# A change to a kernel

A Trainium2 kernel in raw Bass. Each change is traced through the code before it is run; then its result is given, and at the end why.

## The inputs

From the reference program:

~~~python
kernel_name = 'mk_decoder_postln_d1_seqx_r8_180b69'
~~~

The reference program's inputs, by name, type and shape:

~~~text
x: float32 [4, 256, 256]
ctx_2048: float32 [4, 256, 256]
L0_attn_W_K: float32 [16, 128, 256]
L0_attn_W_Q: float32 [16, 128, 256]
L0_attn_W_V: float32 [16, 128, 256]
L0_attn_W_O: float32 [256, 2048]
L0_xattn_q_w: float32 [256, 256]
L0_xattn_q_b: float32 [256]
L0_xattn_k_w: float32 [256, 256]
L0_xattn_k_b: float32 [256]
L0_xattn_v_w: float32 [256, 256]
L0_xattn_v_b: float32 [256]
L0_xattn_k_img_w: float32 [256, 256]
L0_xattn_k_img_b: float32 [256]
L0_xattn_v_img_w: float32 [256, 256]
L0_xattn_v_img_b: float32 [256]
L0_xattn_o_w: float32 [256, 256]
L0_xattn_o_b: float32 [256]
L0_xattn_norm_q_w: float32 [256]
L0_xattn_norm_k_w: float32 [256]
L0_xattn_norm_k_img_w: float32 [256]
L0_ffn_gate_w: float32 [256, 8]
L0_ffn_gate_b: float32 [8]
L0_ffn_w1: float32 [8, 256, 1024]
L0_ffn_b1: float32 [8, 1024]
L0_ffn_w2: float32 [8, 1024, 256]
L0_ffn_b2: float32 [8, 256]
~~~

## The kernel

This version passes the check below. Parts that the changes do not touch are left out, as marked.

~~~python
import concourse.bass as bass
from concourse import mybir
from contextlib import ExitStack
def build_decoder_layer(nc, xT_d, x_d, w_attn_d, ctxT_d, w_x_d, qb_d, kb_d, vb_d, ob_d, nq_d, nk_d,
                        gate_w_d, gate_b_d, w1_d, b1_d, w2_d, b2_d, xs_d, ys_d, out_d):
    f32 = mybir.dt.float32
    f32r = mybir.dt.float32r
    bf16 = mybir.dt.bfloat16
    u32 = mybir.dt.uint32
    i32 = mybir.dt.int32
    ALU = mybir.AluOpType
    ACT = mybir.ActivationFunctionType
    AX = mybir.AxisListType
    P = 128
    D = 256
    DC = D // P
    B = x_d.shape[1] // 2
    TT = x_d.shape[1]
    N = TT * P
    S = N // B
    PAIRS = w_attn_d.shape[0]
    H = 2 * PAIRS
    DH = P
    STEPS = H * B
    XH = 16
    XD = D // XH
    ITEMS = XH * B
    E = w1_d.shape[0]
    F = w1_d.shape[3]
    FC = F // P
    SCALE = float(DH) ** -0.5
    XSCALE = float(XD) ** -0.5
    MASKED = 1e10 * SCALE
    LN_EPS = 1e-5
    RMS_EPS = 1e-6
    PART = 512
# ... lines 37 to 40 left out
    EARLY = 2
    ctx = ExitStack()
    with ctx:
# ... lines 44 to 68 left out
        ctxT = sb(ctx, "ctxT", [P, DC, N])
        w_x = sb(ctx, "w_x", [P, 4, DC, D])
        rows_bc = sb(ctx, "rows_bc", [P, 5, D])
        vb_col = sb(ctx, "vb_col", [P, DC])
        w1 = [sb(ctx, f"w1_{i}", [P, DC, F]) for i in range(2)]
        w2 = [sb(ctx, f"w2_{i}", [P, FC, D]) for i in range(2)]
        b1 = sb(ctx, "b1", [P, E, FC])
        gate_w = sb(ctx, "gate_w", [P, DC, E])
# ... lines 77 to 89 left out
        before = sb(ctx, "before", [P, P], bf16)
# ... lines 91 to 106 left out
        xT_raw = sb(s1, "xT_raw", [P, DC, N])
        xT_hi = sb(s1, "xT_hi", [P, DC, N], f32r)
        xT_lo = sb(s1, "xT_lo", [P, DC, N], f32r)
        w_raw = sb(s1, "w_raw", [P, 4, PART])
        wqk_hi = [sb(s1, f"wqk_hi{i}", [P, PART], f32r) for i in range(2)]
        wqk_lo = [sb(s1, f"wqk_lo{i}", [P, PART], f32r) for i in range(2)]
        wv_hi = sb(s1, "wv_hi", [P, PART], f32r)
        wv_lo = sb(s1, "wv_lo", [P, PART], f32r)
# ... lines 115 to 118 left out
        V = sb(s1, "V", [P, TT, 2 * DH])
# ... lines 120 to 131 left out
        xT1 = sb(s2, "xT1", [P, DC, N])
# ... lines 133 to 137 left out
        xz = [sb(s2, f"xz{i}", [P, DC, S]) for i in range(2)]
# ... lines 139 to 163 left out
        xgT = sb(s3, "xgT", [P, DC, P])
        xg_s = sb(s3, "xg_s", [P, EARLY, D])
        w2_hi1 = sb(s3, "w2_hi1", [P, FC, D], f32r)
        w2_lo1 = sb(s3, "w2_lo1", [P, FC, D], f32r)
        ys = sb(s3, "ys", [P, D])
        w2_hi, w2_lo = (w2_hi0, w2_hi1), (w2_lo0, w2_lo1)
        s3.close()
        bank = [ctx.enter_context(nc.psum_tensor(f"bank{i}", [P, 512], f32)) for i in range(8)]
        ps_qk = bank[0:2]
        ps_s = bank[2:4]
        ps_t = bank[4]
        ps_v = bank[5]
        ps_o = bank[6]
        ps_z = bank[7]
        ps_stack = bank[0:2]
        ps_xt = bank[6:8]
        ps_pv = bank[4]
        ps_m = bank[4]
        ps_zt = bank[5]
        ps_rank = bank[2]
# ... lines 184 to 190 stand in the diff
            x1_ready xt_done xt_evac
            xk_done xv_done k_ready k_ss v_ready q_done q_ready q_ss
            pool_step krs_ready stats_ready rstd_ready weights_ready ln_stats ln_rstd qrs_ready kst_ready qst_ready stk_done stk_evac_act stk_evac_dve const_ready padded v_ones
            xs_done xmax_ready xm_done xm_evac xm_in xst_done xexp_done xpv_done z_evac zt_done z_ready zb_done xz_evac
            xo_done xbias_ready xo_added ln_sums
            x2_ready x2t_done x2t_evac g_in g_done sub_ready gexp_done sel_ready rank_done slots_ready cum_ready
            xs_written xgs_in w_in0 w_in1 b2_in xg_in xgt_done xgt_ready h_done h_gelu h_hi_ready h_split w2_hi_ready w2_split y_done y_evac y_stored
            ylo_in yhi_in0 yhi_in1 yhi_in2 yhi_in3 yhi_in4 yhi_in5 yhi_in6 yhi_in7 var_ready root_ready factors_ready out_ready out_written""".split()
        s = {n: sem(n) for n in names}
        block = ctx.enter_context(nc.Block())
        def pairs_loop(eng, body):
            body(0, first_pair=True)
            with eng.Fori(1, PAIRS - 1) as p:
                body(p)
            body(PAIRS - 1, last_pair=True)
        ROUNDS = [(0, TT - 4), (TT - 4, TT - 2), (TT - 2, TT)]
        H_PARTS = (0, 3, 6)
# ... lines 208 to 216 left out
        def is_last(p):
            return isinstance(p, int) and p == PAIRS - 1
# ... lines 219 to 226 left out
        def z_needed(p, t):
            return 8 * p + (3, 4, 7, 8)[t // 2] if is_last(p) else 8 * p + 5 + t // 2
        def stack_parts(u, normed):
            k = u // 2 % 2
            parts = (stack_k, stack_q)[k][u % 2]
            if k == 1:
                hi = parts[:, :, 0:2 * XD].rearrange("p h (a d) -> p h a d", a=2)
                lo = parts[:, :, 2 * XD:3 * XD]
            else:
                hi = parts[:, :, :].rearrange("p h (a c d) -> p h a c d", a=2, c=2)[:, :, :, 0, :]
                lo = parts[:, :, XD:2 * XD]
            one = normed[:, :].rearrange("p (h d) -> p h d", h=XH)
            two = one.unsqueeze(2).to_broadcast([P, XH, 2, XD])
            return hi, lo, parts[:, :, 0:XD].bitcast(f32), one, two
        def head_rows(h):
            return slice(h % 2 * 4 * XD, (h % 2 + 1) * 4 * XD)
# ... lines 243 to 250 stand in the diff
            sp.dma_start(w_raw[:, 3, :], w_attn_d[0, :, 3, :]).then_inc(s["wo_in"], 16)
            sp.dma_start(acc[:, :, :], x_d).then_inc(s["acc_in"], 16)
            sp.wait_ge(s["wqk_split"], 1)
            sp.dma_start(w_raw[:, 0, :], w_attn_d[1, :, 0, :]).then_inc(s["wqk_in0"], 16)
            sp.wait_ge(s["wv_split"], 1)
            sp.dma_start(w_raw[:, 2, :], w_attn_d[1, :, 2, :]).then_inc(s["wv_in"], 16)
            sp.wait_ge(s["wqk_split"], 2)
            sp.dma_start(w_raw[:, 1, :], w_attn_d[1, :, 1, :]).then_inc(s["wqk_in1"], 16)
            sp.dma_start(ctxT[:, :, :], ctxT_d).then_inc(s["misc_in"], 16)
            sp.dma_start(w_x[:, :, :, :], w_x_d).then_inc(s["misc_in"], 16)
            sp.dma_start(vb_col[:, :], vb_d).then_inc(s["misc_in"], 16)
            for n, row in enumerate((qb_d, kb_d, ob_d, nq_d, nk_d)):
                sp.dma_start(rows_bc[:, n, :], row.partition_broadcast(P)).then_inc(s["misc_in"], 16)
            sp.dma_start(gate_w[:, :, :], gate_w_d).then_inc(s["g_in"], 16)
            sp.dma_start(gate_b[:, :], gate_b_d.partition_broadcast(P)).then_inc(s["g_in"], 16)
            sp.dma_start(b1[:, :, :], b1_d).then_inc(s["g_in"], 16)
            sp.wait_ge(s["x0_written"], 1)
            def next_parts(p):
                sp.wait_ge(s["wqk_split"], 2 * p + 3)
                sp.dma_start(w_raw[:, 0, :], w_attn_d[bass.ds(p + 2, 1), :, 0, :]).then_inc(s["wqk_in0"], 16)
                sp.wait_ge(s["wv_split"], p + 2)
                sp.dma_start(w_raw[:, 2, :], w_attn_d[bass.ds(p + 2, 1), :, 2, :]).then_inc(s["wv_in"], 16)
                sp.wait_ge(s["wo_split"], p + 1)
                sp.dma_start(w_raw[:, 3, :], w_attn_d[bass.ds(p + 1, 1), :, 3, :]).then_inc(s["wo_in"], 16)
                sp.dma_start(xs_d[bass.ds(p * N, N), :].rearrange("(a b) d -> a (b d)", a=P),
                             w1[0][:, :, :].rearrange("p c f -> p (c f)")).then_inc(s["slots_zeroed"], 16)
                sp.dma_start(ys_d[bass.ds((p + 1) * N, N), :].rearrange("(a b) d -> a (b d)", a=P),
                             w1[0][:, :, :].rearrange("p c f -> p (c f)")).then_inc(s["slots_zeroed"], 16)
                sp.wait_ge(s["wqk_split"], 2 * p + 4)
                sp.dma_start(w_raw[:, 1, :], w_attn_d[bass.ds(p + 2, 1), :, 1, :]).then_inc(s["wqk_in1"], 16)
# ... lines 281 to 283 left out
            sp.dma_start(w_raw[:, 3, :], w_attn_d[PAIRS - 1, :, 3, :]).then_inc(s["wo_in"], 16)
            for d, e in [(xs_d, e) for e in range(PAIRS - 2, E)] + [(ys_d, e) for e in range(PAIRS - 1, E)]:
                sp.dma_start(d[e * N:(e + 1) * N, :].rearrange("(a b) d -> a (b d)", a=P),
                             w1[0][:, :, :].rearrange("p c f -> p (c f)")).then_inc(s["slots_zeroed"], 16)
            sp.wait_ge(s["slots_zeroed"], 16 * (2 * E - 1))
# ... lines 289 to 309 left out
            lo = EARLY
            for e in range(E):
                skip = sp.value_load(first_i[0:1, e:e + 1], min_val=0, max_val=N // P - 1) if e < EARLY else 0
                hi = sp.value_load(cum_i[0:1, e:e + 1], min_val=EARLY + 1, max_val=EARLY + 3 * E)
                with sp.Fori(lo, hi) as i:
                    sp.wait_ge(s["xgt_done"], i + 1)
                    row = nc.s_assert_within((i - lo + skip) * P + e * CAP, e * CAP, (e + 1) * CAP - P,
                                             skip_runtime_bounds_check_because="an expert has at most CAP tokens")
                    sp.dma_start(xg[:, :], xs_d[bass.ds(row, P), :]).then_inc(s["xg_in"], 16)
                lo = hi
            sp.wait_ge(s["xgt_done"], lo + 1)
# ... lines 321 to 326 left out
        def _(pool):
# ... lines 328 to 333 left out
            g.memset(ident[:, :], 0.0).then_inc(s["zeroed"], 1)
            g.memset(mask[:, :], 0.0).then_inc(s["zeroed"], 1)
            g.memset(before[:, :], 0.0).then_inc(s["zeroed"], 1)
            pool.wait_ge(s["zeroed"], 3)
            g.affine_select(out=ident[:, :], in_=ident[:, :], compare_op=ALU.not_equal, fill=1.0,
                            base=0, pattern=[[-1, P]], channel_multiplier=1).then_inc(s["ident_ready"], 1)
            for at in (0, 256):
                g.affine_select(out=mask[:, at:at + P], in_=mask[:, at:at + P], compare_op=ALU.is_ge,
                                fill=MASKED, base=0, pattern=[[-1, P]],
                                channel_multiplier=1).then_inc(s["mask_ready"], 1)
            g.affine_select(out=before[:, :], in_=before[:, :], compare_op=ALU.is_ge, fill=1.0,
                            base=0, pattern=[[-1, P]], channel_multiplier=1).then_inc(s["ident_ready"], 1)
            g.memset(ones_bf[:, :], 1.0).then_inc(s["ident_ready"], 1)
            g.memset(sel[:, TT, :], 0.0).then_inc(s["ident_ready"], 1)
            g.memset(zeros_e[:, :], 0.0).then_inc(s["ident_ready"], 1)
            g.iota(iota_e[:, :], pattern=[[1, E]], base=0, channel_multiplier=0,
# ... lines 350 to 355 stand in the diff
            for i in range(2):
                g.memset(stack_k[i][:, :, 3 * XD:4 * XD].bitcast(f32), 0.0).then_inc(s["padded"], 1)
            pool.wait_ge(s["padded"], B + 2)
            for b in range(B):
                g.memset(Vd[b][:, :, :, XD:XD + 1], 1.0).then_inc(s["v_ones"], 1)
            for i in range(2):
                g.memset(stack_k[i][:, :, 3 * XD:3 * XD + 1].bitcast(f32), 1.0).then_inc(s["const_ready"], 1)
            pool.wait_ge(s["x0_written"], 1)
            g.dma_start(ys_d[0:N, :].rearrange("(a b) d -> a (b d)", a=P),
                        w1[0][:, :, :].rearrange("p c f -> p (c f)")).then_inc(s["y_stored"], 16)
            def split(part, hi, lo, hi_sem, hi_count, done):
                pool.nop(nofuse=True)
                g.tensor_copy(hi[:, :], w_raw[:, part, :]).then_inc(hi_sem, 1)
                pool.wait_ge(hi_sem, hi_count)
                g.tensor_tensor(lo[:, :], w_raw[:, part, :], hi[:, :].bitcast(f32), ALU.subtract).then_inc(done, 1)
            def split_wo(p, first_pair=False):
                pool.wait_ge(s["wo_in"], 16 * p + 16)
                if not first_pair:
                    pool.wait_ge(s["o_done"], TT * p)
                split(3, wo_hi, wo_lo, s["wo_hi_ready"], p + 1, s["wo_split"])
            def split_parts(p, first_pair=False, last_pair=False):
                if last_pair:
                    split_wo(p)
                    return
                pool.wait_ge(s["wqk_in0"], 16 * p + 32)
                pool.wait_ge(s["qk_done"], 8 * p + 4)
                split(0, wqk_hi[0], wqk_lo[0], s["wqk_hi_ready"], 2 * p + 1, s["wqk_split"])
                pool.wait_ge(s["wv_in"], 16 * p + 32)
                pool.wait_ge(s["v_done"], TT * p + TT)
                split(2, wv_hi, wv_lo, s["wv_hi_ready"], p + 1, s["wv_split"])
                split_wo(p, first_pair)
# ... lines 387 to 394 stand in the diff
                pool_steps[0] += 1
                ins.then_inc(s["pool_step"], 1)
                pool.wait_ge(s["pool_step"], pool_steps[0])
            def stack_make(u):
                b, k, j = u // 4, u // 2 % 2, u % 2
                t = 2 * b + j
                src, r = ((k_tok, krs), (q_tok, qrs))[k]
                done = s[("kst_ready", "qst_ready")[k]]
                stepped(g.tensor_scalar(kn[:, :], src[:, t, :], r[:, t:t + 1], None, ALU.mult))
                stepped(g.tensor_tensor(kn[:, :], kn[:, :], rows_bc[:, 4 - k, :], ALU.mult))
                if u >= 4:
                    pool.wait_ge(s["stk_done"], 2 * u - 6)
                elif u == 0:
                    pool.wait_ge(s["const_ready"], 4)
                hi, lo, first_hi, one, two = stack_parts(u, kn)
                stepped(g.tensor_copy(hi, two))
                g.tensor_tensor(lo, one, first_hi, ALU.subtract).then_inc(done, 1)
                pool.wait_ge(done, t + 1)
# ... lines 413 to 425 left out
            def scatter(r):
                t0, t1 = ROUNDS[r]
                if r == 0:
                    pool.wait_ge(s["slots_zeroed"], 16 * (2 * E - 1))
# ... lines 430 to 472 left out
            lo = EARLY
            for e in range(E):
                skip = pool.value_load(first_i[0:1, e:e + 1], min_val=0, max_val=N // P - 1) if e < EARLY else 0
                hi = pool.value_load(cum_i[0:1, e:e + 1], min_val=EARLY + 1, max_val=EARLY + 3 * E)
                if e == E - 1:
                    pool.wait_ge(s["y_stored"], lo * 16 + 16)
                    pool.nop(nofuse=True)
                    for t in range(TT):
                        g.indirect_dma_start(y_lo[:, t, :], None, ys_d,
                                             bass.IndirectOffsetOnAxis(ap=slot_i[:, t, 0:1], axis=0))\
                            .then_inc(s["ylo_in"], 16)
                with pool.Fori(lo, hi) as i:
                    pool.wait_ge(s["y_evac"], i + 2)
                    row = nc.s_assert_within((i - lo + skip) * P + e * CAP, e * CAP, (e + 1) * CAP - P,
                                             skip_runtime_bounds_check_because="an expert has at most CAP tokens")
                    g.dma_start(ys_d[bass.ds(row, P), :], ys[:, :]).then_inc(s["y_stored"], 16)
                lo = hi
            pool.wait_ge(s["y_stored"], lo * 16 + 16)
            pool.nop(nofuse=True)
            for t in range(TT):
                g.indirect_dma_start(y_hi[:, t, :], None, ys_d,
# ... lines 494 to 499 stand in the diff
            return ps_s[t % 2][:, 0:D] if t < 4 else ps_v[:, t % 2 * D:t % 2 * D + D]
        def q_bank(b):
            return ps_t if b < 2 else ps_v
        def stack_reads(n):
            batch, m = n // 8, n % 8
            return (6 * batch + (m + 1 if m < 4 else 5 + (m - 4) // 2), 2 * batch + (0 if m < 5 else (m - 3) // 2))
        def on_act(n):
            return n % 8 < 4 or n % 2 == 0
        @block.tensor
        def _(pe):
            mm = nc.tensor.matmul
            def three(out, lh, ll, rh, rl, start, stop):
                mm(out, lh, rh, start=start, stop=False)
                mm(out, lh, rl, start=False, stop=False)
                return mm(out, ll, rh, start=False, stop=stop)
            def qk_unit(p, hh, u, fill=False):
                n = 8 * p + 4 * hh + u
                if u == 0:
                    pe.wait_ge(s["wqk_split"], 2 * p + hh + 1)
                if not (fill and u < 2):
# ... lines 520 to 536 stand in the diff
            def scores(p, st, first_pair):
                hh, b = head_of(p, st)
                pe.wait_ge(s["qk_evac"], 8 * p + 4 * hh + 2 * (b // 2) + 2)
                if not (first_pair and st < 2):
                    pe.wait_ge(s["s_masked"], 8 * p + st - 1)
                ps, q_, k_ = ps_s[st % 2], QT[hh], KT[hh]
                at = b * S
                mm(ps[:, 0:P], q_[:, at:at + P], k_[:, at:at + P], start=True, stop=True)
                mm(ps[:, P:P + S], q_[:, at + P:at + S], k_[:, at:at + S], start=True, stop=True)\
                    .then_inc(s["s_done"], 1)
            def transposes(i, buf, fill=False):
                pe.wait_ge(s["p_norm"], i + 1)
                if not fill:
                    pe.wait_ge(s["pt_evac"], i)
                for k in range(3):
                    last = nc.tensor.transpose(ps_t[:, k * P:(k + 1) * P], Pr[buf][:, k * P:(k + 1) * P], ident[:, :])
                last.then_inc(s["pt_done"], 1)
            def pv(p, st, fill=False):
                hh, b = head_of(p, st)
                i = 8 * p + st
                pe.wait_ge(s["v_evac"], TT * p + 2 * b + 2)
                pe.wait_ge(s["pt_evac"], i + 1)
                if not fill:
                    pe.wait_ge(s["zlo_ready"], i)
                mm(ps_z[:, 0:S], V[:, 2 * b, hh * DH:(hh + 1) * DH], PT[st % 2][:, 0:S], start=True, stop=False)
                mm(ps_z[:, P:S], V[:, 2 * b + 1, hh * DH:(hh + 1) * DH], PT[st % 2][:, S:S + P],
                   start=False, stop=True).then_inc(s["pv_done"], 1)
            def o_unit(p, t, fill=False):
# ... lines 565 to 572 left out
                elif not fill:
                    pe.wait_ge(s["o_added"], TT * p + t)
                for hh in range(2):
                    last = three(ps[:, 0:D], z_hi[:, hh, t * P:(t + 1) * P], z_lo[:, hh, t * P:(t + 1) * P],
                                 wo_hi[:, hh * D:(hh + 1) * D], wo_lo[:, hh * D:(hh + 1) * D], hh == 0, hh == 1)
                last.then_inc(s["o_done"], 1)
            def xk_unit(t):
                pe.wait_ge(s["misc_in"], 16 * 8)
                pe.wait_ge(s["v_evac"], TT * PAIRS)
                if t >= 1:
                    pe.wait_ge(s["k_ready"], t)
                for c in range(DC):
                    last = mm(ps_v[:, 0:D], ctxT[:, c, t * P:(t + 1) * P], w_x[:, 1, c, :],
                              start=c == 0, stop=c == DC - 1)
                last.then_inc(s["xk_done"], 1)
            def xv_unit(t):
# ... lines 589 to 591 left out
                for c in range(DC):
                    last = mm(ps_qk[t % 2][:, 0:D], ctxT[:, c, t * P:(t + 1) * P], w_x[:, 2, c, :],
                              start=c == 0, stop=c == DC - 1)
                last.then_inc(s["xv_done"], 1)
            def attend(p, first_pair=False, last_pair=False):
                for st in range(8):
# ... lines 598 to 602 left out
                    if v_tiles:
                        v_unit(*v_tiles[0])
# ... lines 605 to 607 left out
                    if o_tiles:
                        o_unit(*o_tiles[0], fill=first_pair and st == 7)
                    if started:
                        transposes(8 * p + st - 1, (st - 1) % 2, fill=first_pair and st == 1)
                    if st < 4:
                        qk_unit(p, 1, st)
                    elif not last_pair:
                        qk_unit(p + 1, 0, st - 4)
                    else:
                        xv_unit(2 * (st - 4))
                        xv_unit(2 * (st - 4) + 1)
                    if v_tiles:
                        v_unit(*v_tiles[1])
                    if last_pair and 2 <= st < 6:
                        xk_unit(2 * (st - 2) + 1)
                    if o_tiles:
# ... lines 624 to 637 stand in the diff
            def stack_half(n):
                u, q = n // 2, n % 2
                pe.wait_ge(s[("kst_ready", "qst_ready")[u // 2 % 2]], u // 4 * 2 + u % 2 + 1)
                if n < 2:
                    pe.wait_ge(s["v_ready"], TT)
                else:
                    pe.wait_ge(s["stk_evac_act"], stack_reads(n - 2)[0])
                    if n > 6:
                        pe.wait_ge(s["stk_evac_dve"], stack_reads(n - 2)[1])
                for hp in range(4 * q, 4 * q + 4):
                    last = nc.tensor.transpose(ps_stack[q][:, (hp % 4) * P:(hp % 4 + 1) * P],
                                               (stack_k, stack_q)[u // 2 % 2][u % 2][:, 2 * hp:2 * hp + 2, :]
                                               .rearrange("p a n -> p (a n)").bitcast(f32), ident[:, :])
                last.then_inc(s["stk_done"], 1)
            def xt_unit(t):
                pe.wait_ge(s["x1_ready"], t + 1)
                if t % 4 >= 2:
                    pe.wait_ge(s["xt_evac"], t - 1 if t < 4 else 6)
                for c in range(DC):
# ... lines 657 to 659 left out
            def q_tile(b, j):
# ... lines 661 to 665 left out
                for c in range(DC):
                    last = mm(q_bank(b)[:, j * D:(j + 1) * D], xT1[:, c, t * P:(t + 1) * P], w_x[:, 0, c, :],
                              start=c == 0, stop=c == DC - 1)
# ... lines 669 to 736 left out
            def xo_unit(t):
# ... lines 738 to 746 left out
                for c in range(DC):
                    last = mm(ps_stack[t % 2][:, 0:D], xz[b % 2][:, c, (t % 2) * P:(t % 2 + 1) * P], w_x[:, 3, c, :],
                              start=c == 0, stop=c == DC - 1)
                last.then_inc(s["xo_done"], 1)
            def x2t_unit(v):
# ... lines 752 to 754 left out
                for t in (2 * v, 2 * v + 1):
                    for c in range(DC):
                        at = (t % 2 * DC + c) * P
                        last = nc.tensor.transpose(ps_stack[v % 2][:, at:at + P], acc[:, t, c * P:(c + 1) * P], ident[:, :])
                last.then_inc(s["x2t_done"], 1)
            def gate_unit(r):
# ... lines 761 to 765 left out
                for t in range(t0, t1):
                    for c in range(DC):
                        last = mm(gate_bank(r)[:, t * E * E:(t + 1) * E * E].rearrange("p (a e) -> p a e", e=E),
                                  xT1[:, c, t * P:(t + 1) * P], gate_w[:, c, :].unsqueeze(1).to_broadcast([P, E, E]),
                                  start=c == 0, stop=c == DC - 1)
# ... lines 771 to 783 left out
            def xg_transposes(i):
                if isinstance(i, int) and i < EARLY:
# ... lines 786 to 790 left out
                for c in range(DC):
                    last = nc.tensor.transpose(bank[4][:, c * P:(c + 1) * P], src[:, c * P:(c + 1) * P], ident[:, :])
                last.then_inc(s["xgt_done"], 1)
            def h_products(e, i, a, z):
# ... lines 795 to 797 left out
                for f in range(a, z):
                    pe.wait_ge(s["h_gelu"], i * FC + f + FC - 3)
                    for c in range(DC):
                        last = mm(ps_h[f % 4][:, 0:P], w1[e % 2][:, c, f * P:(f + 1) * P], xgT[:, c, :],
                                  start=c == 0, stop=c == DC - 1)
                    last.then_inc(s["h_done"], 1)
            def y_products(e, i):
# ... lines 805 to 807 left out
                for f in range(FC):
                    if f in H_PARTS:
                        pe.wait_ge(s["h_split"], i * NP + NP + 1 + H_PARTS.index(f))
                    last = three(bank[5][:, 0:D], hT_hi[:, f, :], hT_lo[:, f, :], w2_hi[e % 2][:, f, :],
# ... lines 812 to 885 left out
            y_products(0, 0)
            for e in range(1, EARLY):
                ffn_tile(e, e)
            pe.wait_ge(s["cum_ready"], 1)
            lo = EARLY
            for e in range(E):
                hi = pe.value_load(cum_i[0:1, e:e + 1], min_val=EARLY + 1, max_val=EARLY + 3 * E)
                with pe.Fori(lo, hi) as i:
                    ffn_tile(e, i)
                lo = hi
        @block.scalar
        def _(act):
            A = nc.scalar.activation
            def qk_evac(p, hh, u):
                act.wait_ge(s["qk_done"], 8 * p + 4 * hh + u + 1)
                dst = (QT if u % 2 == 0 else KT)[hh][:, u // 2 * 512:u // 2 * 512 + 512]
# ... lines 902 to 908 stand in the diff
                A(z_hi[:, hh, b * S:(b + 1) * S], ps_z[:, 0:S], ACT.Copy).then_inc(s["zhi_ready"], 1)
            def exps(p, st, first_pair):
                buf = st % 2
                act.wait_ge(s["s_masked"], 8 * p + st + 1)
                if not (first_pair and st < 2):
                    act.wait_ge(s["pt_done"], 8 * p + st - 1)
                A(Pr[buf][:, 0:P], Sm[buf][:, 0:P], ACT.Exp, bias=nmax[buf][:, 0:1], scale=-1.0,
                  accum_out=rsum[buf][:, 0:1])
                A(Pr[buf][:, P:384], Sm[buf][:, P:384], ACT.Exp, bias=nmax[buf][:, 1:2], scale=-1.0,
                  accum_out=rsum[buf][:, 1:2]).then_inc(s["exp_done"], 1)
            def k_squares(t):
                act.wait_ge(s["k_ready"], t + 1)
                if t >= 1:
                    act.wait_ge(s["k_ss"], t)
                A(junk[:, :], k_tok[:, t, :], ACT.Square, accum_out=kss[:, t:t + 1]).then_inc(s["k_ss"], 1)
            def xv_evac(t):
# ... lines 925 to 927 left out
                A(Vd[t // 2][:, t % 2, :, 0:XD], ps_qk[t % 2][:, 0:D].rearrange("p (h d) -> p h d", h=XH), ACT.Copy)\
                    .then_inc(s["v_ready"], 1)
            def evacuate(p, first_pair=False, last_pair=False):
                for st in range(8):
                    v_tiles = [(p, 4 + 2 * st), (p, 5 + 2 * st)] if st < 2 else \
                        [(p + 1, 2 * (st - 6)), (p + 1, 2 * (st - 6) + 1)] if st >= 6 and not last_pair else []
                    if st >= 2 or not first_pair:
                        z_high(*((p, st - 2) if st >= 2 else (p - 1, st + 6)))
                    if v_tiles:
                        v_evac(*v_tiles[0])
                    if last_pair and 3 <= st < 7:
                        k_squares(2 * (st - 3))
                        k_squares(2 * (st - 3) + 1)
                    exps(p, st, first_pair)
                    if st < 4:
                        qk_evac(p, 1, st)
                    elif not last_pair:
                        qk_evac(p + 1, 0, st - 4)
                    else:
                        xv_evac(2 * (st - 4))
# ... lines 948 to 953 stand in the diff
                v_evac(0, t)
            pairs_loop(act, evacuate)
            z_high(PAIRS - 1, 6)
            def stack_read(n):
                b, k, j, q = n // 8, n // 4 % 2, n // 2 % 2, n % 2
                cols = slice(j * P, (j + 1) * P)
                if not on_act(n):
                    return
                act.wait_ge(s["stk_done"], n + 1)
                A((XK, QS)[k][b % 3][:, 4 * q:4 * q + 4, cols], ps_stack[q][:, :].rearrange("p (a n) -> p a n", a=4),
                  ACT.Copy).then_inc(s["stk_evac_act"], 1)
            def q_squares(t):
                act.wait_ge(s["q_ready"], t // 2 + 1)
                if t >= 1:
                    act.wait_ge(s["q_ss"], t)
                else:
# ... lines 970 to 972 left out
                A(junk[:, :], q_tok[:, t, :], ACT.Square, accum_out=qss[:, t:t + 1]).then_inc(s["q_ss"], 1)
            def q_root(a, z):
                act.wait_ge(s["q_ss"], z)
                A(qrs[:, a:z], qss[:, a:z], ACT.Sqrt, scale=1.0 / D / XSCALE ** 2, bias=eps_q[:, 0:1])\
                    .then_inc(s["root_ready"], 1)
            def xt_evac(t):
                act.wait_ge(s["xt_done"], t + 1)
                A(xT1[:, :, t * P:(t + 1) * P], xt_bank(t).rearrange("p (c n) -> p c n", c=DC),
                  ACT.Copy).then_inc(s["xt_evac"], 1)
            def xt_evac_two(t):
                act.wait_ge(s["xt_done"], t + 2)
                A(xT1[:, :, t * P:(t + 2) * P].rearrange("p c (t n) -> p t c n", t=2),
                  ps_v[:, :].rearrange("p (t c n) -> p t c n", t=2, c=DC), ACT.Copy).then_inc(s["xt_evac"], 2)
            def m_evac(u):
# ... lines 987 to 989 left out
                A(xnmT[u % 2][0:8, :], ps_m[0:8, S:S + P], ACT.Copy).then_inc(s["xm_evac"], 1)
            def x_exps(j):
# ... lines 992 to 994 left out
                A(xPT[j % 8][:, :, :], ps_xt[j % 2][:, :].rearrange("p (a n) -> p a n", a=2), ACT.Exp)\
                    .then_inc(s["xexp_done"], 1)
            def z_evac(g):
# ... lines 998 to 1000 left out
                A(zt[g % 2][:, :], ps_pv[:, 0:S], ACT.Copy).then_inc(s["z_evac"], 1)
            def xz_evac(u):
# ... lines 1003 to 1006 left out
                A(xz[b % 2][:, u % 2, :], ps_zt[:, 0:S], ACT.Identity, bias=vb_col[:, u % 2:u % 2 + 1])\
                    .then_inc(s["xz_evac"], 1)
            def x2t_evac(v):
                act.wait_ge(s["x2t_done"], v + 1)
                A(xT1[:, :, 2 * v * P:(2 * v + 2) * P].rearrange("p c (t n) -> p t c n", t=2),
                  ps_stack[v % 2][:, :].rearrange("p (t c n) -> p t c n", t=2, c=DC), ACT.Copy).then_inc(s["x2t_evac"], 1)
            def w2_high(e, a=0, z=FC):
                act.wait_ge(s[f"w_in{e % 2}"], 32 * (e // 2 + 1))
                for f in range(a, z, 2):
                    last = A(w2_hi[e % 2][:, f:f + 2, :], w2[e % 2][:, f:f + 2, :], ACT.Copy)
                if z == FC:
                    last.then_inc(s["w2_hi_ready"], 1)
            def gate_exp():
                act.wait_ge(s["sub_ready"], 1)
                A(probs[:, :, :], probs[:, :, :], ACT.Exp).then_inc(s["gexp_done"], 1)
            def late_sums():
                half = TT // 2
                act.wait_ge(s["o_added"], TT * PAIRS)
                act.wait_ge(s["q_ss"], 2)
                for t in range(half, TT):
                    if t > half:
                        act.wait_ge(s["ln_sums"], t - half)
                    A(junk[:, :], acc[:, t, :], ACT.Identity, accum_out=ln_sum[:, t - half:t - half + 1])\
                        .then_inc(s["ln_sums"], 1)
                act.wait_ge(s["ln_sums"], half)
                A(ln_neg[:, :], ln_sum[:, :], ACT.Copy, scale=-1.0 / D).then_inc(s["ln_sums"], 1)
            def late_squares(a, z):
                half = TT // 2
                act.wait_ge(s["q_ss"], half)
                for t in range(a, z):
                    act.wait_ge(s["ln_sums"], t + 1)
                    A(junk[:, :], acc[:, t, :], ACT.Square, bias=ln_neg[:, t - half:t - half + 1],
                      accum_out=ln_sq[:, t - half:t - half + 1]).then_inc(s["ln_sums"], 1)
            def late_root():
                act.wait_ge(s["ln_sums"], TT + 1)
                A(rstd[:, TT // 2:TT], ln_sq[:, :], ACT.Sqrt, scale=1.0 / D, bias=eps_ln[:, 0:1])\
                    .then_inc(s["root_ready"], 1)
            def norm_root(count, a, z):
                act.wait_ge(s["var_ready"], count)
                A(rstd[:, a:z], mv[:, a:z, 1], ACT.Sqrt, bias=eps_ln[:, 0:1]).then_inc(s["root_ready"], 1)
# ... lines 1047 to 1051 left out
            A(krs[:, 4:TT], kss[:, 4:TT], ACT.Sqrt, scale=1.0 / D, bias=eps_rms[:, 0:1]).then_inc(s["root_ready"], 1)
            act.wait_ge(s["misc_in"], 16 * 8)
# ... lines 1054 to 1063 left out
            for i in range(STEPS_X):
# ... lines 1065 to 1079 left out
                if i == 5:
                    late_squares(6, TT)
                    late_root()
                    A(warm[:, :], eps_rms[:, :], ACT.Exp)
# ... lines 1084 to 1092 left out
                if i == ITEMS + LAG:
                    A(warm[:, :], eps_rms[:, :], ACT.Sqrt)
# ... lines 1095 to 1101 left out
            A(warm[:, :], eps_rms[:, :], ACT.Gelu_apprx_tanh)
            act.wait_ge(s["g_in"], 16 * 3)
            def gelus(e, i):
                for f in range(FC):
# ... lines 1106 to 1108 left out
                    A(hT[:, f, :], ps_h[f % 4][:, 0:P], ACT.Gelu_apprx_tanh, bias=b1[:, e, f:f + 1])\
# ... lines 1110 to 1113 left out
            lo = EARLY
            for e in range(E):
                hi = act.value_load(cum_i[0:1, e:e + 1], min_val=EARLY + 1, max_val=EARLY + 3 * E)
                if 1 <= e < E - 1:
                    act.wait_ge(s["y_done"], lo + 1)
# ... lines 1119 to 1121 left out
                with act.Fori(lo, hi) as i:
                    gelus(e, i)
                if EARLY <= e + 1 < E:
                    w2_high(e + 1)
                lo = hi
            for g in range(TT // 2):
                norm_root(3 + g, 2 * g, 2 * g + 2)
                act.wait_ge(s["factors_ready"], g + 1)
                for t in (2 * g, 2 * g + 1):
                    A(acc[:, t, :], acc[:, t, :], ACT.Identity, scale=rstd[:, t:t + 1], bias=shift[:, t:t + 1])\
                        .then_inc(s["out_ready"], 1)
        @block.vector
        def _(dve):
            v = nc.vector
            chain_count = [0]
            def chained(ins):
                chain_count[0] += 1
                ins.then_inc(s["chain"], 1)
                dve.wait_ge(s["chain"], chain_count[0])
# ... lines 1141 to 1155 stand in the diff
                dve.wait_ge(s["s_done"], 8 * p + st + 1)
                if not (first_pair and st < 2):
                    dve.wait_ge(s["exp_done"], 8 * p + st - 1)
                dve.nop(nofuse=True)
                for a, z in ((0, P), (P, 384)):
                    last = v.tensor_tensor_reduce(out=Sm[buf][:, a:z], in0=ps_s[buf][:, a:z], in1=mask[:, a:z],
                                                  scale=1.0, scalar=BIG, op0=ALU.add, op1=ALU.min,
                                                  accum_out=nmax[buf][:, (a > 0):(a > 0) + 1])
                last.then_inc(s["s_masked"], 1)
            def pt_evac(i, buf, fill=False):
                dve.wait_ge(s["pt_done"], i + 1)
                if not fill:
                    dve.wait_ge(s["pv_done"], i - 1)
                v.tensor_copy(PT[buf][:, :], ps_t[:, 0:384]).then_inc(s["pt_evac"], 1)
            def o_add(p, t, start=False):
                m = TT * p + t
# ... lines 1172 to 1175 left out
            def z_low(p, st):
                hh, b = head_of(p, st)
                dve.wait_ge(s["zhi_ready"], 8 * p + st + 1)
                cols = slice(b * S, (b + 1) * S)
                v.tensor_tensor(z_lo[:, hh, cols], ps_z[:, 0:S], z_hi[:, hh, cols].bitcast(f32), ALU.subtract)\
# ... lines 1181 to 1188 left out
            def k_add(t):
                dve.wait_ge(s["xk_done"], t + 1)
                if t == 0:
                    dve.wait_ge(s["misc_in"], 16 * 8)
                v.tensor_tensor(k_tok[:, t, :], ps_v[:, 0:D], rows_bc[:, 1, :], ALU.add).then_inc(s["k_ready"], 1)
            def soften(p, first_pair=False, last_pair=False):
                for st in range(8):
# ... lines 1196 to 1208 left out
                        o_add(*o_tiles[0], start=first_pair)
                    if st > 0 or not first_pair:
                        pt_evac(8 * p + st - 1, (st - 1) % 2, fill=first_pair and st < 3)
                    normalise(8 * p + st, st % 2)
                    if last_pair and 2 <= st < 6:
                        k_add(2 * (st - 2) + 1)
                    if last_pair and st == 6:
                        rows_stats(0, 2, "ln_stats")
            def rows_stats(a, z, ready):
                dve.wait_ge(s["o_added"], TT * (PAIRS - 1) + z)
                for t in range(a, z):
                    last = v.bn_stats(stats[:, t, :], acc[:, t, :])
                chained(last)
                for t in range(a, z):
                    last = v.bn_aggr(mv[:, t, :], stats[:, t, :])
                last.then_inc(s[ready], 1)
# ... lines 1225 to 1238 stand in the diff
            def stack_make(u):
                t = u % 2
                if t == 1:
                    dve.wait_ge(s["qst_ready"], 1)
                chained(v.scalar_tensor_tensor(out=qn[:, :], in0=q_tok[:, t, :], scalar=qrs[:, t:t + 1],
                                               in1=rows_bc[:, 3, :], op0=ALU.mult, op1=ALU.mult))
                dve.wait_ge(s["const_ready"], 4)
                hi, lo, first_hi, one, two = stack_parts(u, qn)
                chained(v.tensor_copy(hi, two))
                v.tensor_tensor(lo, one, first_hi, ALU.subtract).then_inc(s["qst_ready"], 1)
            def stack_read(n):
                b, k, j, q = n // 8, n // 4 % 2, n // 2 % 2, n % 2
                cols = slice(j * P, (j + 1) * P)
                if on_act(n):
                    return
                dve.wait_ge(s["stk_done"], n + 1)
                v.tensor_copy(QS[b % 3][:, 4 * q:4 * q + 4, cols],
# ... lines 1256 to 1259 left out
            def norm_apply(t, ready):
                v.tensor_scalar(acc[:, t, :], acc[:, t, :], mv[:, t, 0:1], rstd[:, t:t + 1],
                                ALU.subtract, ALU.mult).then_inc(ready, 1)
# ... lines 1263 to 1310 left out
            def gate_select(r):
# ... lines 1312 to 1314 left out
                for k, oneh in enumerate((first, second)):
# ... lines 1316 to 1322 left out
            def gate_shift():
                v.tensor_tensor(probs[:, :, :], logits[:, :, :], over_all(top[:, :, 0]), ALU.subtract)\
# ... lines 1325 to 1349 left out
            def count_tiles():
# ... lines 1351 to 1354 left out
                chained(v.tensor_tensor(full_f[:, :], slot[:, ROUNDS[1][1], 0:EARLY], iota_slot[:, 0:EARLY], ALU.subtract))
                chained(v.tensor_scalar(full_f[:, :], full_f[:, :], P - 0.5, None, ALU.is_ge))
                chained(v.tensor_tensor(tiles_f[:, 0:EARLY], first_f[:, 0:EARLY], full_f[:, :], ALU.subtract))
                chained(v.tensor_scalar(tiles_f[:, 0:EARLY], tiles_f[:, 0:EARLY], 1.0, None, ALU.max))
                chained(v.tensor_tensor(first_f[:, :], first_f[:, :], tiles_f[:, :], ALU.subtract))
# ... lines 1360 to 1362 left out
            def xgt_evac(count_done):
                dve.wait_ge(s["xgt_done"], count_done)
                v.tensor_copy(xgT[:, :, :], bank[4][:, 0:D].rearrange("p (c n) -> p c n", c=DC))\
                    .then_inc(s["xgt_ready"], 1)
            def w2_low(e):
                dve.wait_ge(s["w2_hi_ready"], e + 1)
                for f in range(0, FC, 2):
                    last = v.tensor_tensor(w2_lo[e % 2][:, f:f + 2, :], w2[e % 2][:, f:f + 2, :],
                                           w2_hi[e % 2][:, f:f + 2, :].bitcast(f32), ALU.subtract)
                last.then_inc(s["w2_split"], 1)
            def h_splits(i):
                for q in range(NP):
                    part = slice(H_PARTS[q], (H_PARTS + (FC,))[q + 1])
                    dve.wait_ge(s["h_gelu"], i * FC + FC + part.stop)
                    if q == 0:
                        dve.wait_ge(s["y_done"], i + 1)
                    v.tensor_copy(hT_hi[:, part, :], hT[:, part, :]).then_inc(s["h_hi_ready"], 1)
                    dve.wait_ge(s["h_hi_ready"], i * NP + q + 1)
                    v.tensor_tensor(hT_lo[:, part, :], hT[:, part, :], hT_hi[:, part, :].bitcast(f32),
                                    ALU.subtract).then_inc(s["h_split"], 1)
# ... lines 1383 to 1492 left out
            lo = EARLY
            for e in range(E):
                hi = dve.value_load(cum_i[0:1, e:e + 1], min_val=EARLY + 1, max_val=EARLY + 3 * E)
                if e >= EARLY:
                    w2_low(e)
                with dve.Fori(lo, hi) as i:
# ... lines 1499 to 1501 left out
                lo = hi
# ... lines 1503 to 1507 left out
            def factors(g):
                two = slice(2 * g, 2 * g + 2)
# ... lines 1510 to 1533 left out
    P = 128
# ... lines 1535 to 1578 left out
~~~

## The check

Each version is built for the chip and then run in the instruction-level simulator with its race detector on. The run must end, and the outputs must be finite and agree with the reference within bounds. A version can fail by a data race, a semaphore race, a deadlock, NaN or inf, wrong values, a read of memory that it has not written, or a refusal by the build. The simulator fills memory that was never written with NaN and refuses most reads of bytes that still belong to an earlier tile. The race detector takes semaphore waits and drains, with what follows from them, as order. Queue order serves between TensorE's matmuls and transposes, except in the row-tile case below; on another engine it does not order a compute instruction's write after an earlier compute instruction's read, whatever the distance. It also counts as data races, when nothing orders them, two engines on one PSUM bank and 32-partition quadrant, reads included; two matmuls from different row tiles of one tiling mode into one bank and quadrant; and two Pool instructions in which different Q7 cores both read or both write the same 16 partitions, the cores being counted from each operand's start partition. A wait on an engine's compute instruction covers its earlier compute instructions. Most reads of SBUF or PSUM bytes last written under another tensor's name are refused, padding included.

## Change 1, to the kernel above

~~~diff
--- before.py
+++ after.py
@@ -184,7 +184,7 @@
         ps_gate = bank[3]
         ps_h = (bank[0], bank[1], bank[6], bank[7])
         names = """x_in0 x_in1 acc_in wqk_in0 wqk_in1 wv_in wo_in misc_in
-            x0_written slots_zeroed
+            x0_written slots_zeroed x_hi_act w_hi_act
             zeroed ident_ready mask_ready x_split wqk_hi_ready wqk_split wv_hi_ready wv_split wo_hi_ready wo_split
             qk_done qk_evac v_done v_evac s_done s_masked exp_done rinv_ready p_norm pt_done pt_evac
             pv_done zhi_ready zlo_ready o_done o_added chain
@@ -243,8 +243,8 @@
         @block.sync
         def _(sp):
             half = N // 2
-            sp.dma_start(xT_raw[:, :, 0:half], xT_d[:, :, 0:half]).then_inc(s["x_in0"], 16)
-            sp.dma_start(w_raw[:, 0, :], w_attn_d[0, :, 0, :]).then_inc(s["wqk_in0"], 16)
+            for c in range(DC):
+                sp.dma_start(xT_raw[:, c, 0:half], xT_d[:, c, 0:half]).then_inc(s["x_in0"], 16)
             sp.dma_start(xT_raw[:, :, half:N], xT_d[:, :, half:N]).then_inc(s["x_in1"], 16)
             sp.dma_start(w_raw[:, 2, :], w_attn_d[0, :, 2, :]).then_inc(s["wv_in"], 16)
             sp.dma_start(w_raw[:, 1, :], w_attn_d[0, :, 1, :]).then_inc(s["wqk_in1"], 16)
@@ -350,6 +350,8 @@
                    allow_small_or_imprecise_dtypes=True).then_inc(s["ident_ready"], 1)
             g.iota(iota_slot[:, :], pattern=[[CAP, E]], base=0, channel_multiplier=0,
                    allow_small_or_imprecise_dtypes=True).then_inc(s["ident_ready"], 1)
+            pool.wait_ge(s["wqk_split"], 2)
+            pool.wait_ge(s["wv_split"], 1)
             g.memset(w1[0][:, :, :], 0.0).then_inc(s["x0_written"], 1)
             for b in range(B):
                 g.memset(Vd[b][:, :, :, XD:2 * XD], 0.0).then_inc(s["padded"], 1)
@@ -387,8 +389,6 @@
                 pool.wait_ge(s["wqk_in1"], 16 * p + 32)
                 pool.wait_ge(s["qk_done"], 8 * p + 8)
                 split(1, wqk_hi[1], wqk_lo[1], s["wqk_hi_ready"], 2 * p + 2, s["wqk_split"])
-            pool.wait_ge(s["wqk_split"], 2)
-            pool.wait_ge(s["wv_split"], 1)
             pairs_loop(pool, split_parts)
             pool_steps = [0]
             def stepped(ins):
@@ -494,6 +494,8 @@
                                      bass.IndirectOffsetOnAxis(ap=slot_i[:, t, 1:2], axis=0)).then_inc(s[f"yhi_in{t}"], 16)
         def o_bank(p, t):
             return ps_v if is_last(p) and t in (5, 7) else ps_o
+        def v_bank(p, t):
+            return ps_o if isinstance(p, int) and p == 0 and t % 2 == 1 else ps_v
         def gate_bank(r):
             return ps_stack[0] if r == 0 else ps_gate
         def xt_bank(t):
@@ -520,17 +522,22 @@
                     pe.wait_ge(s["qk_evac"], n - 1)
                 cols = slice(u // 2 * 512, u // 2 * 512 + 512)
                 for c in range(DC):
+                    if fill:
+                        pe.wait_ge(s["x_split"], u // 2 * DC + c + 1)
                     a = u % 2 * 256 + c * P
                     last = three(ps_qk[u % 2][:, :], wqk_hi[hh][:, a:a + P], wqk_lo[hh][:, a:a + P],
                                  xT_hi[:, c, cols], xT_lo[:, c, cols], c == 0, c == DC - 1)
                 last.then_inc(s["qk_done"], 1)
-            def v_unit(p, t, fill=False):
+            def v_unit(p, t):
                 if t == 0:
                     pe.wait_ge(s["wv_split"], p + 1)
-                if not (fill and t == 0):
+                if isinstance(p, int) and p == 0:
+                    if t >= 2:
+                        pe.wait_ge(s["v_evac"], t - 1)
+                else:
                     pe.wait_ge(s["v_evac"], TT * p + t)
                 for c in range(DC):
-                    last = three(ps_v[:, 0:D], xT_hi[:, c, t * P:(t + 1) * P], xT_lo[:, c, t * P:(t + 1) * P],
+                    last = three(v_bank(p, t)[:, 0:D], xT_hi[:, c, t * P:(t + 1) * P], xT_lo[:, c, t * P:(t + 1) * P],
                                  wv_hi[:, c * 256:(c + 1) * 256], wv_lo[:, c * 256:(c + 1) * 256],
                                  c == 0, c == DC - 1)
                 last.then_inc(s["v_done"], 1)
@@ -624,14 +631,10 @@
                         o_unit(*o_tiles[1])
                     if started:
                         pv(prev_p, prev, fill=first_pair and st == 1)
-            pe.wait_ge(s["x_split"], 2)
-            for u in range(2):
+            for u in range(4):
                 qk_unit(0, 0, u, fill=True)
-            pe.wait_ge(s["x_split"], 4)
-            for u in range(2, 4):
-                qk_unit(0, 0, u)
             for t in range(4):
-                v_unit(0, t, fill=True)
+                v_unit(0, t)
             pe.wait_ge(s["ident_ready"], 7)
             pairs_loop(pe, attend)
             transposes(STEPS - 1, 1)
@@ -902,7 +905,7 @@
                 A(dst, ps_qk[u % 2][:, :], ACT.Copy, scale=1.0 if u % 2 == 0 else -SCALE).then_inc(s["qk_evac"], 1)
             def v_evac(p, t):
                 act.wait_ge(s["v_done"], TT * p + t + 1)
-                A(V[:, t, :], ps_v[:, 0:D], ACT.Copy).then_inc(s["v_evac"], 1)
+                A(V[:, t, :], v_bank(p, t)[:, 0:D], ACT.Copy).then_inc(s["v_evac"], 1)
             def z_high(p, st):
                 hh, b = head_of(p, st)
                 act.wait_ge(s["pv_done"], 8 * p + st + 1)
@@ -948,6 +951,20 @@
                         xv_evac(2 * (st - 4) + 1)
                     if v_tiles:
                         v_evac(*v_tiles[1])
+            act.dma_start(w_raw[:, 0, :], w_attn_d[0, :, 0, :]).then_inc(s["wqk_in0"], 16)
+            def high_x(half, c):
+                act.wait_ge(s[f"x_in{half}"], (16, 32)[c] if half == 0 else 16)
+                cols = slice(half * 512, (half + 1) * 512)
+                A(xT_hi[:, c, cols], xT_raw[:, c, cols], ACT.Copy).then_inc(s["x_hi_act"], 1)
+            def high_w(part, hi, loaded):
+                act.wait_ge(s[loaded], 16)
+                A(hi[:, :], w_raw[:, part, :], ACT.Copy).then_inc(s["w_hi_act"], 1)
+            high_w(0, wqk_hi[0], "wqk_in0")
+            high_x(0, 1)
+            high_x(1, 0)
+            high_x(1, 1)
+            high_w(2, wv_hi, "wv_in")
+            high_w(1, wqk_hi[1], "wqk_in1")
             for u in range(4):
                 qk_evac(0, 0, u)
             for t in range(4):
@@ -1141,15 +1158,11 @@
             def inverse(dst, count):
                 dve.wait_ge(s["root_ready"], count)
                 return v.reciprocal(dst, dst)
-            def split_x(half):
+            def low_x(half, c):
                 cols = slice(half * 512, (half + 1) * 512)
-                dve.wait_ge(s[f"x_in{half}"], 16)
-                for c in range(DC):
-                    chained(v.tensor_copy(xT_hi[:, c, cols], xT_raw[:, c, cols]))
-                    v.tensor_tensor(xT_lo[:, c, cols], xT_raw[:, c, cols], xT_hi[:, c, cols].bitcast(f32),
-                                    ALU.subtract).then_inc(s["x_split"], 1)
-            def split_w(part, hi, lo, done):
-                chained(v.tensor_copy(hi[:, :], w_raw[:, part, :]))
+                v.tensor_tensor(xT_lo[:, c, cols], xT_raw[:, c, cols], xT_hi[:, c, cols].bitcast(f32),
+                                ALU.subtract).then_inc(s["x_split"], 1)
+            def low_w(part, hi, lo, done):
                 v.tensor_tensor(lo[:, :], w_raw[:, part, :], hi[:, :].bitcast(f32), ALU.subtract).then_inc(done, 1)
             def mask_max(p, st, first_pair):
                 buf = st % 2
@@ -1225,14 +1238,18 @@
             v.memset(eps_ln[:, :], LN_EPS)
             v.memset(eps_rms[:, :], RMS_EPS)
             v.memset(eps_q[:, :], RMS_EPS / XSCALE ** 2)
-            split_x(0)
-            dve.wait_ge(s["wqk_in0"], 16)
-            split_w(0, wqk_hi[0], wqk_lo[0], s["wqk_split"])
-            split_x(1)
-            dve.wait_ge(s["wv_in"], 16)
-            split_w(2, wv_hi, wv_lo, s["wv_split"])
-            dve.wait_ge(s["wqk_in1"], 16)
-            split_w(1, wqk_hi[1], wqk_lo[1], s["wqk_split"])
+            dve.wait_ge(s["x_in0"], 16)
+            chained(v.tensor_copy(xT_hi[:, 0, 0:512], xT_raw[:, 0, 0:512]))
+            low_x(0, 0)
+            dve.wait_ge(s["w_hi_act"], 1)
+            low_w(0, wqk_hi[0], wqk_lo[0], s["wqk_split"])
+            for n, (half, c) in enumerate(((0, 1), (1, 0), (1, 1))):
+                dve.wait_ge(s["x_hi_act"], n + 1)
+                low_x(half, c)
+            dve.wait_ge(s["w_hi_act"], 2)
+            low_w(2, wv_hi, wv_lo, s["wv_split"])
+            dve.wait_ge(s["w_hi_act"], 3)
+            low_w(1, wqk_hi[1], wqk_lo[1], s["wqk_split"])
             dve.wait_ge(s["mask_ready"], 2)
             dve.wait_ge(s["acc_in"], 16)
             pairs_loop(dve, soften)
~~~

### Trace

**Step 1. Hunks in order.**
- Names: two new semaphores, `x_hi_act` and `w_hi_act`.
- SP: the first half of `xT_raw` now comes in two DMAs, one per `c`, each adding 16 to `x_in0`. The load of `w_raw[:, 0, :]` leaves SP.
- Pool: the waits `wqk_split` 2 and `wv_split` 1 move ahead of the memset of `w1[0]`.
- PE helpers: `v_bank` sends odd tiles of pair 0 to `ps_o` (bank 6) and the rest to `ps_v` (bank 5).
- `qk_unit` with `fill` waits on `x_split` per chunk. `v_unit` loses `fill` and gets new `v_evac` counts.
- PE prologue: four fill units, no block waits on `x_split`.
- ACT: `v_evac` reads `v_bank`. A DMA of `w_raw[:, 0, :]` and six high-part copies into `wqk_hi`, `wv_hi`, `xT_hi` are added.
- DVE: `low_x` and `low_w` replace the splits; one high copy, (half 0, c 0), remains.

**Step 2. Pool's moved waits: can they close a cycle?** Pool now stops before `x0_written` until DVE has produced `wqk_split` 2 and `wv_split` 1. DVE needs the loads and ACT's high parts for these. SP issues its initial w_raw loads, then waits `wqk_split` 1, `wv_split` 1 and `wqk_split` 2, and only afterwards waits `x0_written`. PE's `ident_ready` 7 comes from Pool instructions placed before the moved waits. ACT's six added high-part copies wait on loads only. No printed edge returns to Pool, so there is no cycle here.

**Step 3. `w_raw[:, 0, :]` and `wqk_in0`.** ACT's DMA adds the first 16, and `high_w(0, ...)` waits 16. SP's next DMA on the same semaphore, for pair 1, follows `sp.wait_ge(s["wqk_split"], 1)`. That increment is on `low_w(0, ...)`, which DVE issues after `w_hi_act` 1, hence after ACT's copy and its wait. So the second 16 cannot arrive before the first wait has passed, and the overwrite follows both readers. `wv_in` and `wqk_in1` work alike: `w_hi_act` 2 gates `wv_split` 1, and `w_hi_act` 3 gates `wqk_split` 2.

**Step 4. `x_in0`.** SP runs:
`for c in range(DC): sp.dma_start(xT_raw[:, c, 0:half], ...).then_inc(s["x_in0"], 16)`.
With DC = 2, two DMAs are issued back to back with no wait between them, and the final value is 32. The readers are:
- ACT `high_x(0, 1)`: waits `(16, 32)[c]` = 32, the full total.
- DVE: `dve.wait_ge(s["x_in0"], 16)` and then `v.tensor_copy(xT_hi[:, 0, 0:512], xT_raw[:, 0, 0:512])`.

Can 16 be reached without the c = 0 load having landed? The Trainium skill's DMA page says that a DMA's 16 is made of completion increments by engines that finish independently. It also says that completion is not FIFO per issuing engine, and that two DMAs in flight sharing a semaphore can satisfy a wait meant for the first. Each load covers 128 partitions, so k = 16. For instance, 10 increments from c = 0 and 6 from c = 1 make 16 while six engines still owe c = 0 data. Being on one SP queue does not repair that. Nothing DVE does earlier waits for either load: the lines just before are memsets of the eps tiles.

So different increments can meet the wait on 16. In the old version one DMA fed `x_in0`, and its 16 was the whole total.

**Step 5. Could a later wait cover the read?** The DVE copy comes directly after that wait. `x_hi_act` 1, which does inherit the total of 32, is waited only after `low_x(0, 0)` and `low_w(0, ...)`. The c = 0 copy and its subtraction both depend on the ambiguous 16. The finding stands.

**Step 6. Remaining high/low pairs.** `high_x(1, 0)` and `high_x(1, 1)` wait `x_in1` 16, fed by one DMA. DVE's loop waits `x_hi_act` 1, 2, 3 for (0,1), (1,0), (1,1), matching ACT's order. Those waits also carry the raw load, because ACT waited on it before copying. `high_x(0, 1)` is sound at 32.

**Step 7. PE's `x_split` counts.** `u // 2 * DC + c + 1` gives 1, 2 for u = 0 and u = 1, then 3, 4 for u = 2 and u = 3. DVE increments in order (0,0), (0,1), (1,0), (1,1). PE therefore sees both lo and, through DVE's wait, ACT's hi. Later units come after value 4. The `qk_evac` guard still skips only u < 2 in the fill.

**Step 8. PSUM banks for V.** Pair 0: t = 0 goes to bank 5 and t = 1 to bank 6 without a wait, both fresh in the printed order. t = 2 waits `v_evac` 1, the evacuation of tile 0 on the same bank; t = 3 waits 2; t = 7 waits 6. ACT's `v_evac(0, t)` uses the same `v_bank`, after `v_done` t + 1. PE writes one bank while ACT reads the other, so the pair does not collide. For p = 1 the first unit waits `v_evac` 8. In the symbolic loop `isinstance` is false, giving `ps_v` and the old count.

Does `o_unit` reuse bank 6 too early? Its leading waits are left out. PE's own `pv(0, st)` for b = 3 waits `v_evac` 8, and the pair-1 V unit does too; the first `o_unit` is at st 7 according to its fill argument. Tile 7 is evacuated at ACT's st = 1, so a z dependency through ACT's later `z_high` covers it as well.

**Step 9. Operand legality.** ACT copying SBUF fp32 into an f32r tile is of the kind `z_high` already uses, from PSUM; ScalarE may read and write SBUF. A plain copy DMA from ACT is HWDGE and legal. Pool later rewrites `wqk_hi[0]` only after `qk_done` 4 and `wqk_split` 2, so ACT's write precedes it.

**Step 10. Weighing.** Banks, chunk counts, Pool's reordered waits and the weight handoff hold. The single fault is DVE's partial wait of 16 on a semaphore that two unordered DMAs raise to 32. It sits at the start of the kernel and exists on every schedule as an ambiguous wait, whereas actually reading stale or NaN bytes needs an unlucky completion order. The forecast is a report of a semaphore race; a data race on `xT_raw[:, 0, 0:512]` is the second reading of the same fault.

Verdict before the run: it fails with a semaphore race (chance of passing: 8 in 100).

### Result

The version failed with a semaphore race.

~~~text
SemaphoreRace: DVE (I-5814) waits for semaphore $100 x_in0 >= 16, which can be met by SP (I-52) (incremented it to 16) and also by SP (I-53) (incremented it to 32): on hardware the wait may pass after either.
~~~

## Trying a fix

Step 4 found this fault. DVE's wait on `x_in0` for 16, semaphore $100, can be met by SP's instruction I-52, counted to 16, or I-53, counted to 32. These are its c = 0 and c = 1 loads. Each load needs a semaphore of its own.

~~~diff
--- before.py
+++ after.py
@@ -185,5 +185,5 @@
         ps_h = (bank[0], bank[1], bank[6], bank[7])
         names = """x_in0 x_in1 acc_in wqk_in0 wqk_in1 wv_in wo_in misc_in
-            x0_written slots_zeroed x_hi_act w_hi_act
+            x0_written slots_zeroed x_hi_act w_hi_act x_in0b
             zeroed ident_ready mask_ready x_split wqk_hi_ready wqk_split wv_hi_ready wv_split wo_hi_ready wo_split
             qk_done qk_evac v_done v_evac s_done s_masked exp_done rinv_ready p_norm pt_done pt_evac
@@ -245,5 +245,5 @@
             half = N // 2
             for c in range(DC):
-                sp.dma_start(xT_raw[:, c, 0:half], xT_d[:, c, 0:half]).then_inc(s["x_in0"], 16)
+                sp.dma_start(xT_raw[:, c, 0:half], xT_d[:, c, 0:half]).then_inc(s[("x_in0", "x_in0b")[c]], 16)
             sp.dma_start(xT_raw[:, :, half:N], xT_d[:, :, half:N]).then_inc(s["x_in1"], 16)
             sp.dma_start(w_raw[:, 2, :], w_attn_d[0, :, 2, :]).then_inc(s["wv_in"], 16)
@@ -954,5 +954,5 @@
             act.dma_start(w_raw[:, 0, :], w_attn_d[0, :, 0, :]).then_inc(s["wqk_in0"], 16)
             def high_x(half, c):
-                act.wait_ge(s[f"x_in{half}"], (16, 32)[c] if half == 0 else 16)
+                act.wait_ge(s["x_in0b" if half == 0 else "x_in1"], 16)
                 cols = slice(half * 512, (half + 1) * 512)
                 A(xT_hi[:, c, cols], xT_raw[:, c, cols], ACT.Copy).then_inc(s["x_hi_act"], 1)
~~~

DVE's 16 on `x_in0` now comes from the c = 0 load alone, and ACT's 16 on `x_in0b` from the c = 1 load, the only chunk of half 0 that `high_x` reads. Both are full totals. The name list grows to 126 entries; counted from $100 it stays below 256. A left-out reader of `x_in0` expecting 32 would hang but is unlikely. The remaining risk is a second fault, in the bank or handoff changes, that this race hid. Chance of passing: 88 in 100.

The patched version passed the check.

The run confirms that, with one semaphore per load, no wait of the patched version is reported as ambiguous; it was not run on a chip. The patch cures the fault: DVE still starts on c = 0 without waiting for c = 1, and it gives up no overlap or part of the change. It costs one more semaphore. Separate semaphores are not the only sound form: a DVE wait for 32 on a shared `x_in0` would also show that the c = 0 load has landed, but DVE would then wait for c = 1 as well. The hang that the forecast allowed for in left-out lines did not occur. The bank and handoff hunks passed together and were not tested alone.

## Why change 1 failed

The Trainium skill's DMA page decides the case: a DMA's 16 is a sum over engines that finish independently, so while two DMAs in flight share a semaphore, a count of 16 does not show that either has landed. Before the change one DMA fed `x_in0`, and its 16 was the full total. A chip would be exposed too: DVE could copy `xT_raw` columns that have not landed. Such a run of this kernel: not run.

The trace in hindsight. The forecast was right, by the right cause. Step 4 decided it, and step 5 added that `x_hi_act` 1 is waited too late to cover the read. The counts in steps 7 and 8 recompute.

Step 8 placed the first `o_unit` at st 7 from its fill argument, and the lines that choose `o_tiles` are left out. The patched version keeps the `v_bank` lines, the moved Pool waits and the per-chunk `x_split` waits, which settles those doubts for the simulator only.

To carry over. When one load is split into several DMAs in flight, check that no reader waits for a partial total of a semaphore they share: the full total, or one semaphore per DMA, shows that a given piece has landed.
